# Starting the expert phase after two routed batches, with the third batch's row buffer moved inside the similarity scores and the batch pipeline reordered

A Trainium2 kernel in raw Bass, reviewed for correctness before it was run.

## The reference

~~~python
import numpy as np
import jax
import jax.numpy as jnp
def _softmax(x, axis=-1):
    return jax.nn.softmax(x, axis=axis)
def _gelu(x):
    return jax.nn.gelu(x, approximate=True)
def _silu(x):
    return jax.nn.silu(x)
def _sigmoid(x):
    return jax.nn.sigmoid(x)
def _layernorm(x, axis=-1, eps=1e-05):
    m = jnp.mean(x, axis=axis, keepdims=True)
    v = jnp.var(x, axis=axis, keepdims=True)
    return (x - m) / jnp.sqrt(v + eps)
def _scatter_add(tgt, idx, src, axis=0):
    return tgt.at[idx].add(src)
def _segment_sum(src, seg, n):
    return jax.ops.segment_sum(src, seg, n)
kernel_name = 'mk_flamingo_gated_d1_seqx_r4_f5b802'
def setup_inputs(seed: int=0):
    np.random.seed(seed)
    _w = jnp.asarray
    def _rec_inputs():
        import jax
        import jax.numpy as jnp
        _rk = jax.random.key(seed)
        x = 0.5 + 0.2887 * jax.random.normal(jax.random.fold_in(_rk, 1), (4, 512, 512), jnp.float32)
        _lenS = 512 - jax.random.randint(jax.random.fold_in(_rk, 7), (4,), 0, max(1, 512 // 4) + 1, jnp.int32)
        _lenS2 = 512 - jax.random.randint(jax.random.fold_in(_rk, 8), (4,), 0, max(1, 512 // 4) + 1, jnp.int32)
        _ctx_512P = jax.random.normal(jax.random.fold_in(_rk, 11), (4, 16, 128), jnp.float32)
        _ctx_512c = jax.random.dirichlet(jax.random.fold_in(_rk, 511), 0.3 * jnp.ones((16,), jnp.float32), (4, 512))
        _ctx_512t = jnp.einsum('bsk,bkd->bsd', _ctx_512c, _ctx_512P)
        _ctx_512t = _ctx_512t * jax.lax.rsqrt(jnp.mean(jnp.square(_ctx_512t)) + 1e-12) * 0.953939
        ctx_512 = -0.000392918 + 0.999932 * (_ctx_512t + 0.3 * jax.random.normal(jax.random.fold_in(_rk, 611), (4, 512, 128), jnp.float32))
        _g = jax.random.normal(jax.random.fold_in(_rk, 9001), (2, 1), jnp.float32)
        _g = jnp.sign(_g) * jnp.maximum(jnp.abs(_g), 1.0) + (_g == 0) * 1.0
        g_xattn = _g[0]
        g_ffn = _g[1]
        return (x, ctx_512, g_xattn, g_ffn)
    x, ctx_512, g_xattn, g_ffn = _rec_inputs()
    def _L0_xattn_setup():
        import jax, jax.numpy as jnp
        import numpy as np
        B, N, D = (16, 512, 128)
        H = 4
        TOP_K_RATIO = 0.3
        key = jax.random.key(seed)
        k1, k2, k3, k4 = jax.random.split(key, 4)
        h = jax.random.normal(k1, (B, N, D), dtype=jnp.float32)
        adj_raw = jax.random.uniform(k2, (B, N, N), dtype=jnp.float32)
        lim = 1.0 / np.sqrt(D)
        Wq = jax.random.uniform(k3, (D, D), minval=-lim, maxval=lim, dtype=jnp.float32)
        Wk = jax.random.uniform(k4, (D, D), minval=-lim, maxval=lim, dtype=jnp.float32)
        gamma_raw = jnp.float32(-0.85)
        return {'h': h, 'adj_raw': adj_raw, 'Wq': Wq, 'Wk': Wk, 'gamma_raw': gamma_raw}
    _L0_xattn_all = _L0_xattn_setup()
    _L0_xattn_in = {k: v for k, v in _L0_xattn_all.items() if k in ('Wq', 'Wk', 'gamma_raw')}
    del _L0_xattn_all
    def _L0_ffn_setup():
        import jax, jax.numpy as jnp
        import numpy as np
        NUM_ACT = 2
        key = jax.random.key(seed)
        k1, k2, k3, k4, k5 = jax.random.split(key, 5)
        B, S, D, I, E = (4, 128, 512, 1024, 8)
        x = jax.random.normal(k1, (B, S, D), dtype=jnp.float32)
        gate_w = jax.random.normal(k2, (E, D), dtype=jnp.float32) * 0.02
        w1 = jax.random.normal(k3, (E, I, D), dtype=jnp.float32) * 0.02
        w2 = jax.random.normal(k4, (E, D, I), dtype=jnp.float32) * 0.02
        w3 = jax.random.normal(k5, (E, I, D), dtype=jnp.float32) * 0.02
        return {'x': x, 'gate_w': gate_w, 'w1': w1, 'w2': w2, 'w3': w3}
    _L0_ffn_all = _L0_ffn_setup()
    _L0_ffn_in = {k: v for k, v in _L0_ffn_all.items() if k in ('gate_w', 'w1', 'w2', 'w3')}
    del _L0_ffn_all
    return {'x': x, 'ctx_512': ctx_512, 'g_xattn': g_xattn, 'g_ffn': g_ffn, 'L0_xattn_Wq': _L0_xattn_in['Wq'], 'L0_xattn_Wk': _L0_xattn_in['Wk'], 'L0_xattn_gamma_raw': _L0_xattn_in['gamma_raw'], 'L0_ffn_gate_w': _L0_ffn_in['gate_w'], 'L0_ffn_w1': _L0_ffn_in['w1'], 'L0_ffn_w2': _L0_ffn_in['w2'], 'L0_ffn_w3': _L0_ffn_in['w3']}
def reference(x, ctx_512, g_xattn, g_ffn, L0_xattn_Wq, L0_xattn_Wk, L0_xattn_gamma_raw, L0_ffn_gate_w, L0_ffn_w1, L0_ffn_w2, L0_ffn_w3):
    import jax
    import jax.numpy as jnp
    def _L0_xattn_ref(h, adj_raw, Wq, Wk, gamma_raw):
        import jax, jax.numpy as jnp
        import numpy as np
        B, N, D = (16, 512, 128)
        H = 4
        TOP_K_RATIO = 0.3
        b, n, dm = h.shape
        d = dm // H
        Q = (h @ Wq.T).reshape(b, n, H, d).transpose(0, 2, 1, 3)
        K = (h @ Wk.T).reshape(b, n, H, d).transpose(0, 2, 1, 3)
        sim = jnp.einsum('bhnd,bhmd->bnm', Q, K) / (jnp.sqrt(jnp.float32(d)) * H)
        k = max(1, int(n * TOP_K_RATIO))
        topk_vals = jax.lax.top_k(sim, k)[0]
        threshold = topk_vals[:, :, -1:]
        sparse_mask = (sim >= threshold).astype(sim.dtype)
        A_learned = jax.nn.sigmoid(sim) * sparse_mask
        A_learned = (A_learned + jnp.swapaxes(A_learned, -1, -2)) * 0.5
        gamma = jax.nn.sigmoid(gamma_raw)
        return (1.0 - gamma) * adj_raw + gamma * A_learned
    def _L0_ffn_ref(x, gate_w, w1, w2, w3):
        import jax, jax.numpy as jnp
        import numpy as np
        NUM_ACT = 2
        B, S, D = x.shape
        xt = x.reshape(-1, D)
        scores = jnp.einsum('ti,ei->te', xt, gate_w)
        probs = jax.nn.softmax(scores, axis=-1)
        expert_weights, expert_indices = jax.lax.top_k(probs, NUM_ACT)
        expert_weights = expert_weights / expert_weights.sum(axis=-1, keepdims=True)
        x1 = jax.nn.silu(jnp.einsum('ti,eoi->teo', xt, w1))
        x3 = jnp.einsum('ti,eoi->teo', xt, w3)
        expert_outs_all = jnp.einsum('teo,eio->tei', x1 * x3, w2)
        sel = jnp.take_along_axis(expert_outs_all, expert_indices[:, :, None], axis=1)
        out = jnp.einsum('tai,ta->ti', sel, expert_weights)
        return out.reshape(B, S, D)
    x = x + jnp.tanh(g_xattn[0]) * _L0_xattn_ref(ctx_512, _layernorm(x, axis=-1), L0_xattn_Wq, L0_xattn_Wk, L0_xattn_gamma_raw)
    x = x + jnp.tanh(g_ffn[0]) * _L0_ffn_ref(_layernorm(x, axis=-1), L0_ffn_gate_w, L0_ffn_w1, L0_ffn_w2, L0_ffn_w3)
    return x
_drawn_inputs = setup_inputs
def setup_inputs(seed=0):
    import zlib
    import numpy as np
    out = dict(_drawn_inputs(seed))
    spreads = {}
    factors = {}
    for name, (base, spread) in spreads.items():
        noise = np.random.default_rng([zlib.crc32(name.encode()), seed]).standard_normal(out[name].shape)
        drawn = base * np.exp(spread * noise) if base else spread * noise
        out[name] = jnp.asarray(drawn.astype(out[name].dtype))
    for name, factor in factors.items():
        out[name] = (out[name] * factor).astype(out[name].dtype)
    return out
~~~

## The kernel before

This version passed the check below.

Parts that the change does not touch are left out, as marked.

~~~python
from contextlib import ExitStack
import concourse.bass as bass
from concourse import mybir
F32 = mybir.dt.float32
F32R = mybir.dt.float32r
BF16 = mybir.dt.bfloat16
I8 = mybir.dt.int8
I32 = mybir.dt.int32
U32 = mybir.dt.uint32
ALU = mybir.AluOpType
ACT = mybir.ActivationFunctionType
AX = mybir.AxisListType
P = 128
B, N, D = 4, 512, 512
TOKENS = B * N
TB = N // P
TILES = B * TB
HALF = TILES // 2
KTH = int(N * 0.3)
SIM_SCALE = 1.0 / (32.0 ** 0.5 * 4.0)
EPS = 1e-5
XBUFS = 3
A_ON_VECTOR = (3,)
EARLY = 2
E, I = 8, 1024
DC = D // P
IC = I // P
COLS = 512
REGION = TOKENS + P
META = D
ROW = D + E + 1
GROUPS, OPS, OPW = 3, 4, 1024
SEARCH = 4
ON_VECTOR = 2
WINDOW = 8
AIM = KTH - (WINDOW + 1) / 2
ON_POOL = 12
BIG = 3.0e38
W2_BY_ACT = 3
MOST_BLOCKS = 2 * TOKENS // P + E
def build(nc, x, ctxT, wqT, wkT, gateT, weights, gains, out):
    routed = nc.dram_tensor("routed", (E * REGION, ROW), F32).ap()
    x_tiles = x.rearrange("(b i p) d -> b p i d", p=P, i=TB)
    out_tiles = out[0:TOKENS, :].rearrange("(b i p) d -> b p i d", p=P, i=TB)
    w_groups = weights.rearrange("e p (q n) -> e q p n", q=GROUPS)
    stack = ExitStack()
    with stack:
        def sb(name, shape, dt=F32, on=stack):
            return on.enter_context(nc.sbuf_tensor(name, shape, dt))
        def sem(name):
            return stack.enter_context(nc.semaphore(name))
        raw = sb("raw", [P, GROUPS, OPS * OPW])
        w_hi = [sb(f"w{q}_hi", [P, OPS, OPW], F32R) for q in range(2)]
        w_lo = [sb(f"w{q}_lo", [P, OPS, OPW], F32R) for q in range(2)]
        ident = sb("ident", [P, P])
        meta_next = sb("meta_next", [P, E])
# ... lines 57 to 64 left out
        table = sb("table", [1, 5 * E], I32)
        pad = sb("pad", [P, ROW])
        part1 = ExitStack()
        S = sb("S", [P, TILES, N], F32, part1)
        work = sb("work", [P, 4096 + TB * ROW + 2 * D], F32, part1)
        xb_own = sb("xb_own", [P, XBUFS - 1, TB, D], F32, part1)
        rows_own = sb("rows_own", [P, TB, ROW], F32, part1)
        wq = sb("wq", [P, P], F32, part1)
        wk = sb("wk", [P, P], F32, part1)
# ... lines 74 to 81 left out
        sim_stats = sb("sim_stats", [P, B, TB, 6], F32, part1)
        sim_mv = sb("sim_mv", [P, TILES, 2], F32, part1)
        sim_sd = sb("sim_sd", [P, TILES], F32, part1)
        half_pow = sb("half_pow", [P, TILES], F32, part1)
        rsqrt_pow = sb("rsqrt_pow", [P, TB], F32, part1)
        low = sb("low", [P, TILES, 2], F32, part1)
        high = sb("high", [P, TILES, 2], F32, part1)
        probe = sb("probe", [P, TILES, 2], F32, part1)
        act_sum = sb("act_sum", [P, TILES], F32, part1)
        is_low = sb("is_low", [P, HALF, 2], I32, part1)
        is_high = sb("is_high", [P, HALF, 2], I32, part1)
        in_window = sb("in_window", [P, TILES], I32, part1)
        span = sb("span", [P, HALF, 2], F32, part1)
        frac = sb("frac", [P, HALF], F32, part1)
        inv = sb("inv", [P, HALF], F32, part1)
        count = sb("count", [P, TILES], F32, part1)
        top8 = sb("top8", [P, TILES, 8], F32, part1)
        rank8 = sb("rank8", [P, TILES, 8], F32, part1)
        pick = sb("pick", [P, TILES, 8], F32, part1)
        thr = sb("thr", [P, TILES], F32, part1)
        settled = sb("settled", [P, 1], F32, part1)
        settled_i = sb("settled_i", [P, 1], I32, part1)
# ... lines 104 to 124 left out
        place = sb("place", [P, TB, E], F32, part1)
        place_of = sb("place_of", [P, TB, 2, E], F32, part1)
        place_f = sb("place_f", [P, TB, 2], F32, part1)
        place_i = sb("place_i", [P, B, TB, 2], I32, part1)
        token_no = sb("token_no", [P, TILES], I32, part1)
        early_i = sb("early_i", [P, 1], I32, part1)
        blk_i = sb("blk_i", [P, E], I32, part1)
        blk_j = sb("blk_j", [P, E], I32, part1)
        blk_f = sb("blk_f", [P, E], F32, part1)
        blk_1 = sb("blk_1", [P, E], F32, part1)
        table_f = sb("table_f", [P, 5 * E], F32, part1)
        part1.close()
        xtile = sb("xtile", [P, ROW])
        xT_hi = sb("xT_hi", [P, DC, P], F32R)
        xT_lo = sb("xT_lo", [P, DC, P], F32R)
        hT_hi = sb("hT_hi", [P, 2, COLS], F32R)
        hT_lo = sb("hT_lo", [P, 2, COLS], F32R)
        act_g = sb("act_g", [P, 2, COLS])
        h = sb("h", [P, 2, COLS])
        y = sb("y", [P, D])
        w_hi.append(sb("w2_hi", [P, OPS, OPW], F32R))
        w_lo.append(sb("w2_lo", [P, OPS, OPW], F32R))
        ctx_sb = work[:, 0:2048].rearrange("p (b n) -> p b n", b=B)
        QT, KT = ([work[:, first + 512 * k:first + 512 * (k + 1)] for k in range(2)] for first in (3072, 4096))
        flags = [work[:, 3072 + 256 * k:3328 + 256 * k].bitcast(BF16) for k in range(ON_VECTOR)]
        signs = [work[:, 3840 + 128 * k:3968 + 128 * k].bitcast(I8) for k in range(2 * (HALF - ON_VECTOR))]
        IN_WORK = (4096 + TB * ROW + 2 * D) // N
        masked = [work[:, N * k:N * (k + 1)] for k in range(IN_WORK)]
        masked += [rows_own[:, :, :].rearrange("p i n -> p (i n)")[:, N * k:N * (k + 1)] for k in range(TILES - IN_WORK)]
        below = [raw[:, 2, TB * D + 128 * k:TB * D + 128 * (k + 1)].bitcast(I8) for k in range(TILES)]
        left_over = masked[TILES - 1]
        A = [work[:, 2048 * k:2048 * (k + 1)].rearrange("p (i n) -> p i n", i=TB) for k in range(2)]
        rows = [rows_own, work[:, 4096:4096 + TB * ROW].rearrange("p (i n) -> p i n", i=TB),
                S[:, :, :].rearrange("p t n -> p (t n)")[:, 0:TB * ROW].rearrange("p (i n) -> p i n", i=TB), rows_own]
        xfT = [work[:, 4096 + TB * ROW + D * k:4096 + TB * ROW + D * (k + 1)] for k in range(2)]
        xb = [xb_own[:, k, :, :] for k in range(XBUFS - 1)] + [raw[:, 2, 0:TB * D].rearrange("p (i n) -> p i n", i=TB)]
        bank = [stack.enter_context(nc.psum_tensor(f"bank{k}", [P, COLS], F32)) for k in range(8)]
        GATE, UP, Y_BANK, X_BANK = (0, 2), (1, 3), 7, 6
        H_BANK = (4, 5)
        scores_ps = bank[6][:, 0:TB * E].rearrange("p (i e) -> p i e", e=E)
        rank_ps = bank[7][:, 0:TB * E].rearrange("p (i e) -> p i e", e=E)
        early_ps = bank[7][:, TB * E:TB * E + 1]
        total_ps = bank[0][:, 0:E]
        settled_ps = bank[6][0:1, 64:65]
        wqk_in, gate_in, gain_in_s = sem("wqk_in"), sem("gate_in"), sem("gain_in_s")
        ctx_in = [sem(f"ctx_in{b}") for b in range(B)]
        x_in = [sem(f"x_in{k}") for k in range(XBUFS)]
        raw_in = [sem(f"raw_in{q}") for q in range(GROUPS)]
        raw_in_0 = [sem(f"raw_in_0_{q}") for q in range(GROUPS)]
        consts = sem("consts")
        qk_mm, qk_out, sim_mm, sim_out = sem("qk_mm"), sem("qk_out"), sem("sim_mm"), sem("sim_out")
        sim_moments, sd_set = sem("sim_moments"), sem("sd_set")
        probe_set = [sem("probe_set0"), sem("probe_set1")]
        act_counted = [sem("act_counted0"), sem("act_counted1")]
        probe_final, flagged, masked_own, masked_pool = sem("probe_final"), sem("flagged"), sem("masked_own"), sem("masked_pool")
        top8_set, all_counted = sem("top8_set"), sem("all_counted")
        settled_set, settled_mm, thr_set = sem("settled_set"), sem("settled_mm"), sem("thr_set")
        gains_act, gains_set = sem("gains_act"), sem("gains_set")
        ln1_stats, ln2_stats, base_set = sem("ln1_stats"), sem("ln2_stats"), sem("base_set")
        ln1_set, ln2_set, pads_in = sem("ln1_set"), sem("ln2_set"), sem("pads_in")
        sig_set, A_set, AA_mm, x1_set = sem("sig_set"), sem("A_set"), sem("AA_mm"), sem("x1_set")
        x1_stored = [sem(f"x1_stored{k}") for k in range(XBUFS)]
        rows_set, xfT_mm, xfT_out, scores_mm = sem("rows_set"), sem("xfT_mm"), sem("xfT_out"), sem("scores_mm")
        lead_set, share_set, mask_set, rank_mm = sem("lead_set"), sem("share_set"), sem("mask_set"), sem("rank_mm")
        place_set, routed_in, total_mm = sem("place_set"), [sem(f"routed_in{b}") for b in range(B)], sem("total_mm")
        early_set, first_pads_in = sem("early_set"), sem("first_pads_in")
        table_set, pool_step = sem("table_set"), sem("pool_step")
# ... lines 192 to 195 left out
        gate_mm, up_mm = [sem("gate_mm0"), sem("gate_mm1")], [sem("up_mm0"), sem("up_mm1")]
        silu_set, h_set = [sem("silu_set0"), sem("silu_set1")], [sem("h_set0"), sem("h_set1")]
        hT_mm, hhi_set = [sem("hT_mm0"), sem("hT_mm1")], [sem("hhi_set0"), sem("hhi_set1")]
        hT_set = [sem("hT_set0"), sem("hT_set1")]
        y_mm, y_set, y_added = sem("y_mm"), sem("y_set"), sem("y_added")
        def entry(eng, row, e, least, most):
            return eng.value_load(table[0:1, bass.ds(e + row * E, 1)], min_val=least, max_val=most)
        def blocks(eng, e):
            first = entry(eng, 0, e, 0, MOST_BLOCKS - 1)
            end = entry(eng, 1, e, 1, MOST_BLOCKS)
            return eng.Fori(first, end)
        block = stack.enter_context(nc.Block())
        @block.sync
        def _(sp):
            sp.dma_start(wq[:, :], wqT).then_inc(wqk_in, 16)
            sp.dma_start(wk[:, :], wkT).then_inc(wqk_in, 16)
            for b in range(B):
                sp.dma_start(ctx_sb[:, b, :], ctxT[:, b, :]).then_inc(ctx_in[b], 16)
            for b in range(XBUFS):
                sp.dma_start(xb[b][:, :, :], x_tiles[b]).then_inc(x_in[b], 16)
            sp.dma_start(gate_w[:, :, :], gateT).then_inc(gate_in, 16)
            for q in range(2):
                sp.dma_start(raw[:, q, :], w_groups[0, q]).then_inc(raw_in_0[q], 16)
            for b in range(B):
                k = b % XBUFS
                sp.wait_ge(x1_set, TB * (b + 1))
                sp.dma_start(out_tiles[b], xb[k][:, :, :]).then_inc(x1_stored[k], 16)
                if b + XBUFS < B:
                    sp.wait_ge(x1_stored[k], 16)
                    sp.wait_ge(rows_set, TB * (b + 1))
                    sp.dma_start(xb[k][:, :, :], x_tiles[b + XBUFS]).then_inc(x_in[k], 16)
            sp.wait_ge(early_set, 1)
            early = sp.value_load(early_blocks[0:1, 0:1], min_val=0, max_val=TOKENS // P)
            for b in range(B - 1):
                sp.wait_ge(routed_in[b], 16 * 2 * TB)
            def fill_up(e, done):
                at = entry(sp, 4, e, 0, E * REGION - P)
                sp.dma_start(routed[bass.ds(at, P), :], pad[:, :]).then_inc(done, 16)
            with sp.If(early < 1):
                sp.wait_ge(table_set, 1)
                fill_up(0, first_pads_in)
                sp.wait_ge(first_pads_in, 16)
                sp.wait_ge(routed_in[B - 1], 16 * 2 * TB)
            with sp.Else():
                sp.nop()
            sp.dma_start(xtile[:, :], routed[0:P, :]).then_inc(xtile_in, 16)
            sp.wait_ge(x1_stored[XBUFS - 1], 16)
            sp.dma_start(raw[:, 2, :], w_groups[0, 2]).then_inc(raw_in_0[2], 16)
            sp.wait_ge(table_set, 1)
            sp.wait_ge(xtile_in, 16)
            with sp.Fori(0, E) as e:
                fill_up(e, pads_in)
                first = entry(sp, 0, e, 0, MOST_BLOCKS - 1)
                some = entry(sp, 3, e, 1, REGION // P)
                with sp.Fori(0, some) as j:
                    with sp.If(first + j >= 1):
                        sp.wait_ge(pads_in, e * 16 + 16)
                        sp.wait_ge(routed_in[B - 1], 16 * 2 * TB)
                        sp.wait_ge(xtile_free, first + j)
                        sp.dma_start(xtile[:, :], routed[bass.ds(e * REGION + j * P, P), :]).then_inc(xtile_in, 16)
                    with sp.Else():
                        sp.nop()
            end = sp.value_load(table[0:1, 2 * E - 1:2 * E], min_val=1, max_val=MOST_BLOCKS)
            sp.wait_ge(xtile_free, end)
            sp.dma_start(xtile[:, :], routed[0:P, :]).then_inc(xtile_in, 16)
        @block.gpsimd
        def _(pool):
            nc.gpsimd.memset(half_pow[:, :], 0.5)
            nc.gpsimd.memset(rsqrt_pow[:, :], -0.5)
            nc.gpsimd.memset(ident[:, :], 0.0)
            nc.gpsimd.memset(no_shift[:, :], 0)
            nc.gpsimd.memset(upper[:, :], 1.0)
            nc.gpsimd.memset(ones_b[:, :], 1.0)
            nc.gpsimd.memset(ones_f[:, :], 1.0)
            nc.gpsimd.memset(pad[:, :], 0.0)
            nc.gpsimd.memset(before[:, 0, :], 0.0)
            nc.gpsimd.iota(rank8[:, :, :], [[0, TILES], [1, 8]], 1, 0, allow_small_or_imprecise_dtypes=True)
            nc.gpsimd.iota(expert_no[:, :, :, :], [[0, 2 * TB], [1, E]], 0, 0, allow_small_or_imprecise_dtypes=True)
            nc.gpsimd.iota(region_row[:, :, :], [[0, TB], [REGION, E]], 0, 0, allow_small_or_imprecise_dtypes=True)
            nc.gpsimd.iota(token_no[:, :], [[P, TILES]], 0, 1)
            pool.drain()
            nc.gpsimd.affine_select(out=ident[:, :], in_=ident[:, :], compare_op=ALU.not_equal, fill=1.0,
                                    base=0, pattern=[[-1, P]], channel_multiplier=1)
            nc.gpsimd.affine_select(out=upper[:, :], in_=upper[:, :], compare_op=ALU.is_gt, fill=0.0,
                                    base=0, pattern=[[1, P]], channel_multiplier=-1)
            nc.gpsimd.iota(pad[:, ROW - 1:ROW].bitcast(I32), [[0, 1]], TOKENS, 1)
            pool.drain()
            nc.gpsimd.memset(small[:, 0:1], 0.0).then_inc(consts, 1)
            pool.wait_ge(consts, 1)
            pool.dma_start(out[TOKENS:TOKENS + P, :], pad[:, 0:D]).then_inc(y_added, 16)
            for half in range(2):
# ... lines 287 to 303 left out
            def route(b):
                pool.wait_ge(place_set, b + 1)
                for i in range(TB):
                    for k in range(2):
                        nc.gpsimd.indirect_dma_start(
                            routed, bass.IndirectOffsetOnAxis(ap=place_i[:, b, i, k:k + 1], axis=0),
                            rows[b][:, i, :], None, bounds_check=E * REGION - 1, oob_is_err=True,
                        ).then_inc(routed_in[b], 16)
            pool.wait_ge(gains_set, 1)
            for b in range(EARLY):
# ... lines 314 to 337 left out
            pool.wait_ge(y_added, 16)
            for k in range(XBUFS):
                pool.wait_ge(x1_stored[k], 16 * len(range(k, B, XBUFS)))
            def add_blocks(e):
                with blocks(pool, e) as g:
# ... lines 343 to 368 left out
        def _(pe):
# ... lines 370 to 386 left out
            nc.tensor.matmul(settled_ps, ones_f[:, :], settled[:, :], start=True, stop=True).then_inc(settled_mm, 1)
            def add_transposed(b, tiles):
                At = A[b % 2]
                pe.wait_ge(A_set, b + 1)
                for i in tiles:
                    if b > 0:
# ... lines 393 to 396 left out
                        last.then_inc(AA_mm, 1)
                        continue
                    nc.tensor.matmul(bank[i][:, :], ident[:, :], At[:, i, :], start=True, stop=False)
                    for j in range(TB):
                        last = nc.tensor.matmul(bank[i][:, j * P:(j + 1) * P], At[:, j, i * P:(i + 1) * P],
                                                ident[:, :], start=False, stop=(j == TB - 1))
                    last.then_inc(AA_mm, 1)
            def scores(b):
                if b == 0:
                    pe.wait_ge(gate_in, 16)
                def transpose_tile(i):
                    pe.wait_ge(rows_set, TB * b + i + 1)
                    if TB * b + i >= 2:
                        pe.wait_ge(xfT_out, TB * b + i - 1)
                    for c in range(DC):
                        last = nc.tensor.transpose(bank[4 + i % 2][:, c * P:(c + 1) * P], rows[b][:, i, c * P:(c + 1) * P], ident[:, :])
                    last.then_inc(xfT_mm, 1)
                transpose_tile(0)
                for i in range(TB):
                    if i + 1 < TB:
                        transpose_tile(i + 1)
                    pe.wait_ge(xfT_out, TB * b + i + 1)
                    for c in range(DC):
                        last = nc.tensor.matmul(scores_ps[:, i, :], xfT[i % 2][:, c * P:(c + 1) * P], gate_w[:, c, :],
                                                start=(c == 0), stop=(c == DC - 1))
                    last.then_inc(scores_mm, 1)
            def ranks(b):
                pe.wait_ge(mask_set, b + 1)
                for i in range(TB):
                    nc.tensor.matmul(rank_ps[:, i, :], upper[:, :], mask[:, i, :], start=True, stop=False)
                    for j in range(i):
                        nc.tensor.matmul(rank_ps[:, i, :], ones_b[:, :], mask[:, j, :], start=False, stop=False)
                    last = nc.tensor.matmul(rank_ps[:, i, :], ones_b[:, :], before[:, b, :], start=False, stop=True)
                if b == B - 2:
                    last = nc.tensor.matmul(early_ps, ones_b[:, :], before[:, b + 1, 0:1], start=True, stop=True)
                last.then_inc(rank_mm, 1)
            add_transposed(0, range(TB))
            add_transposed(1, range(TB))
            scores(0)
            for b in range(1, B):
                if b + 1 < B:
                    add_transposed(b + 1, range(TB // 2))
                ranks(b - 1)
                if b + 1 < B:
                    add_transposed(b + 1, range(TB // 2, TB))
                scores(b)
            pe.wait_ge(mask_set, B)
            nc.tensor.matmul(total_ps, ones_b[:, :], before[:, B, :], start=True, stop=True).then_inc(total_mm, 1)
            ranks(B - 1)
            def three(out_ap, hi, lo, hi_w, lo_w, start, stop):
                nc.tensor.matmul(out_ap, hi, hi_w, start=start, stop=False)
                nc.tensor.matmul(out_ap, lo, hi_w, start=False, stop=False)
                return nc.tensor.matmul(out_ap, hi, lo_w, start=False, stop=stop)
            def transpose_x(n):
                pe.wait_ge(xtile_in, n * 16)
                for c in range(DC):
                    last = nc.tensor.transpose(bank[X_BANK][:, c * P:(c + 1) * P], xtile[:, c * P:(c + 1) * P], ident[:, :])
                last.then_inc(xT_mm, 1)
            def first_layer(s, which, c):
                into = (GATE if which == 0 else UP)[s]
                cols = slice(which * COLS, (which + 1) * COLS)
                last = three(bank[into][:, :], xT_hi[:, c, :], xT_lo[:, c, :], w_hi[s][:, c, cols], w_lo[s][:, c, cols],
                             c == 0, c == DC - 1)
                if c == DC - 1:
                    last.then_inc((gate_mm if which == 0 else up_mm)[s], 1)
            def transpose_h(s):
                for c in range(DC):
                    last = nc.tensor.transpose(bank[H_BANK[s]][:, c * P:(c + 1) * P], h[:, s, c * P:(c + 1) * P], ident[:, :])
                last.then_inc(hT_mm[s], 1)
            def second_layer(chunks):
                for k in chunks:
                    s, cols = k // DC, slice(k % DC * P, (k % DC + 1) * P)
                    w_cols = slice(k % 2 * COLS, (k % 2 + 1) * COLS)
                    last = three(bank[Y_BANK][:, :], hT_hi[:, s, cols], hT_lo[:, s, cols], w_hi[2][:, k // 2, w_cols],
                                 w_lo[2][:, k // 2, w_cols], k == 0, k == IC - 1)
                return last
            transpose_x(1)
            pe.wait_ge(table_set, 1)
            with pe.Fori(0, E) as e:
# ... lines 476 to 510 left out
        def _(act):
# ... lines 512 to 543 left out
                for j in steps:
                    nc.scalar.activation(w_hi[q][:, j, :], raw[:, q, j * OPW:(j + 1) * OPW], ACT.Copy).then_inc(hi_set[q], 1)
            act.wait_ge(raw_in_0[0], 16)
            split_high(0, range(OPS))
            act.wait_ge(probe_final, 1)
            for t in range(ON_POOL // 2):
                act.wait_ge(masked_pool, t + 1)
                count_masked(t)
            for t in range(ON_POOL, TILES):
                act.wait_ge(masked_own, t - ON_POOL + 1)
                count_masked(t)
            for t in range(ON_POOL // 2, ON_POOL):
                act.wait_ge(masked_pool, t + 1)
                last = count_masked(t)
            last.then_inc(all_counted, 1)
            def sigmoids(b):
                if b >= 2:
                    act.wait_ge(AA_mm, TB * (b - 1))
                    act.wait_ge(x1_set, TB * (b - 2) + 1)
                act.wait_ge(top8_set, TILES // 2)
                act.wait_ge(all_counted, 1)
                nc.scalar.activation(A[b % 2], S[:, b * TB:(b + 1) * TB, :], ACT.Sigmoid, scale=SIM_SCALE).then_inc(sig_set, 1)
            def xfT_copies(b):
                for i in range(TB):
                    act.wait_ge(xfT_mm, TB * b + i + 1)
                    if TB * b + i >= 2:
                        act.wait_ge(scores_mm, TB * b + i - 1)
                    nc.scalar.activation(xfT[i % 2], bank[4 + i % 2][:, :], ACT.Copy).then_inc(xfT_out, 1)
            def normal_rows(b):
                act.wait_ge(ln2_set, b + 1)
                if b < 2:
                    act.wait_ge(thr_set, 1)
                if b == 2:
                    act.wait_ge(A_set, 2)
                if b == 3:
                    act.wait_ge(routed_in[0], 16 * 2 * TB)
                for i in range(TB):
                    nc.scalar.activation(rows[b][:, i, 0:D], xb[b % XBUFS][:, i, :], ACT.Identity, bias=ln_o[:, 1, b, i:i + 1],
                                         scale=ln_r[:, 1, b, i:i + 1]).then_inc(rows_set, 1)
            def late_base(b):
                act.wait_ge(ln1_set, b + 1)
                for i in range(TB):
                    nc.scalar.activation(xb[b % XBUFS][:, i, :], xb[b % XBUFS][:, i, :], ACT.Identity,
                                         bias=ln_o[:, 0, b, i:i + 1], scale=ln_s[:, b, i:i + 1]).then_inc(base_set, 1)
            def shares(b):
                act.wait_ge(lead_set, b + 1)
                nc.scalar.activation(share[:, :, :], lead[:, :, :], ACT.Sigmoid).then_inc(share_set, 1)
            sigmoids(0)
            sigmoids(1)
            act.wait_ge(raw_in_0[1], 16)
            split_high(1, range(OPS))
            sigmoids(2)
            normal_rows(0)
            xfT_copies(0)
            for b in range(1, B):
                if b + 2 < B:
                    sigmoids(b + 2)
                shares(b - 1)
                normal_rows(b)
                xfT_copies(b)
                if b == 1:
                    late_base(2)
                    late_base(3)
            shares(B - 1)
            nc.scalar.preload_act_table(ACT.Silu)
            act.wait_ge(total_mm, 1)
            act.wait_ge(routed_in[1], 16 * 2 * TB)
            def x_high(n):
                act.wait_ge(xT_mm, n)
                nc.scalar.activation(xT_hi[:, :, :], bank[X_BANK][:, :].rearrange("p (c n) -> p c n", c=DC), ACT.Copy).then_inc(xhi_set, 1)
            def silu(s, nth):
                act.wait_ge(gate_mm[s], nth)
                nc.scalar.activation(act_g[:, s, :], bank[GATE[s]][:, :], ACT.Silu).then_inc(silu_set[s], 1)
            def h_high(s, nth):
                act.wait_ge(hT_mm[s], nth)
                nc.scalar.activation(hT_hi[:, s, :], bank[H_BANK[s]][:, :], ACT.Copy).then_inc(hhi_set[s], 1)
            x_high(1)
            act.wait_ge(raw_in_0[2], 16)
            split_high(2, range(OPS))
            act.wait_ge(table_set, 1)
            with act.Fori(0, E) as e:
                change = entry(act, 2, e, 0, 1 << 20)
                arrived = act.snap(e * 16 + 16)
                with blocks(act, e) as g:
                    nth = act.snap(g + 1)
                    silu(0, nth)
                    silu(1, nth)
                    h_high(0, nth)
                    x_high(nth + 1)
                    h_high(1, nth)
                    with act.If(g == change):
                        act.wait_ge(up_mm[0], nth)
                        act.wait_ge(raw_in[0], arrived)
                        split_high(0, range(OPS))
                        act.wait_ge(up_mm[1], nth)
                        act.wait_ge(raw_in[1], arrived)
# ... lines 640 to 647 left out
        def _(dve):
            V = nc.vector
            def stats(k, b, done):
                for i in range(TB):
                    V.bn_stats(ln_stats[:, i, :], xb[b % XBUFS][:, i, :])
                dve.drain()
                for i in range(TB):
# ... lines 655 to 657 left out
            def x_stats(b):
                dve.wait_ge(x_in[b % XBUFS], 16 * (b // XBUFS + 1))
                stats(0, b, ln1_stats)
            V.memset(low[:, :, 1], 360.0)
# ... lines 662 to 726 left out
            dve.drain()
            for t in range(TILES):
                V.tensor_scalar(masked[t], S[:, t, :], probe[:, t, 0:1], -BIG, ALU.is_ge, ALU.mult).then_inc(flagged, 1)
            dve.drain()
            for t in range(ON_POOL, TILES):
                V.tensor_tensor(masked[t], masked[t], S[:, t, :], ALU.add).then_inc(masked_own, 1)
            for t in range(TILES):
                if t < ON_POOL:
                    dve.wait_ge(masked_pool, t + 1)
# ... lines 736 to 740 left out
            dve.drain()
            V.tensor_tensor(pick[:, :, :], rank8[:, :, :], count[:, :].unsqueeze(2).to_broadcast([P, TILES, 8]), ALU.is_equal)
            dve.drain()
            V.tensor_reduce(settled[:, :], pick[:, :, :], AX.XY, ALU.add).then_inc(settled_set, 1)
# ... lines 745 to 752 left out
            with dve.If(rows_settled < TOKENS):
                with dve.Fori(0, TILES) as t:
                    V.tensor_copy(left_over, S[:, bass.ds(t, 1), :].squeeze(1))
                    dve.drain()
# ... lines 757 to 770 left out
            def mask_A(b):
                dve.wait_ge(sig_set, b + 1)
                for i in range(TB):
                    t = b * TB + i
                    last = V.scalar_tensor_tensor(A[b % 2][:, i, :], S[:, t, :], thr[:, t:t + 1], A[b % 2][:, i, :],
                                                  ALU.is_ge, ALU.mult)
                last.then_inc(A_set, 1)
            def add_A(b):
                if b in A_ON_VECTOR:
                    dve.drain()
                    for i in range(TB):
                        dve.wait_ge(base_set, TB * b + i + 1)
                        V.scalar_tensor_tensor(xb[b % XBUFS][:, i, :], A[b % 2][:, i, :], c2, xb[b % XBUFS][:, i, :],
                                               ALU.mult, ALU.add)
                    dve.drain()
            def x1(b):
                add_A(b)
                for i in range(TB):
                    dve.wait_ge(AA_mm, TB * b + i + 1)
                    dve.wait_ge(base_set, TB * b + i + 1)
                    V.scalar_tensor_tensor(xb[b % XBUFS][:, i, :], bank[i][:, :], c2, xb[b % XBUFS][:, i, :],
                                           ALU.mult, ALU.add).then_inc(x1_set, 1)
                dve.drain()
                stats(1, b, ln2_stats)
            def choose(b):
# ... lines 796 to 818 left out
                    V.tensor_tensor(table_f[:, 4 * E:5 * E], total_ps, region_row[:, 0, :], ALU.add)
                    V.tensor_scalar(blk_f[:, :], total_ps, float(P - 1), None, ALU.add)
                dve.wait_ge(share_set, b + 1)
                V.tensor_scalar(share[:, :, :], share[:, :, :], tanh_f, None, ALU.mult)
                dve.drain()
                V.tensor_tensor(weighed[:, :, :, :], chosen[:, :, :, :], share[:, :, :].unsqueeze(3).to_broadcast([P, TB, 2, E]), ALU.mult)
                if last_one:
                    V.tensor_copy(blk_i[:, :], blk_f[:, :])
                dve.drain()
                V.tensor_tensor(rows[b][:, :, META:META + E], weighed[:, :, 0, :], weighed[:, :, 1, :], ALU.add)
                V.tensor_copy(rows[b][:, :, ROW - 1].bitcast(I32), token_no[:, b * TB:(b + 1) * TB])
                if last_one:
                    V.tensor_single_scalar(blk_j[:, :], blk_i[:, :], 7, ALU.logical_shift_right)
                dve.wait_ge(rank_mm, b + 1)
                V.tensor_tensor(place[:, :, :], rank_ps, region_row[:, :, :], ALU.add)
                dve.drain()
                V.tensor_tensor(place_of[:, :, :, :], chosen[:, :, :, :], place[:, :, :].unsqueeze(2).to_broadcast([P, TB, 2, E]), ALU.mult)
                if last_one:
                    V.tensor_copy(blk_f[:, :], blk_j[:, :])
                dve.drain()
                V.tensor_reduce(place_f[:, :, :], place_of[:, :, :, :], AX.X, ALU.add)
                if last_one:
                    V.tensor_scalar(table_f[:, 3 * E:4 * E], blk_f[:, :], 1.0, None, ALU.max)
                dve.drain()
                V.tensor_copy(place_i[:, b, :, :], place_f[:, :, :]).then_inc(place_set, 1)
                if last_one:
                    V.tensor_tensor_scan(table_f[:, E:2 * E], blk_1[:, :], table_f[:, 3 * E:4 * E], 0.0, ALU.mult, ALU.add)
                    dve.drain()
                    V.tensor_tensor(table_f[:, 0:E], table_f[:, E:2 * E], table_f[:, 3 * E:4 * E], ALU.subtract)
                    V.tensor_scalar(table_f[:, 2 * E:3 * E - 1], table_f[:, E:2 * E - 1], -1.0, None, ALU.add)
                    V.memset(table_f[:, 3 * E - 1:3 * E], float(1 << 16))
                    dve.drain()
                    V.tensor_copy(table[0:1, :], table_f[0:1, :]).then_inc(table_set, 1)
                if b == B - 2:
                    V.tensor_copy(early_i[:, :], early_ps)
                    dve.drain()
                    V.tensor_single_scalar(early_blocks[:, :], early_i[:, :], 7, ALU.logical_shift_right).then_inc(early_set, 1)
            def split_low(q, n, steps):
                for j in steps:
                    dve.wait_ge(hi_set[q], (n - 1) * OPS + j + 1)
                    V.tensor_tensor(w_lo[q][:, j, :], raw[:, q, j * OPW:(j + 1) * OPW], w_hi[q][:, j, :].bitcast(F32),
                                    ALU.subtract).then_inc(lo_set[q], 1)
            mask_A(0)
            mask_A(1)
            x_stats(2)
            x1(0)
            mask_A(2)
            x1(1)
            choose(0)
            x_stats(3)
            mask_A(3)
            for b in range(2, B):
                x1(b)
                choose(b - 1)
            choose(B - 1)
            V.memset(small[:, 5:6], 0.0).then_inc(y_out, 1)
            def x_low(n):
                dve.wait_ge(xhi_set, n)
                V.tensor_copy(meta_next[:, :], xtile[:, META:META + E])
                V.tensor_copy(token_next[:, :], xtile[:, ROW - 1:ROW].bitcast(I32)).then_inc(xtile_free, 1)
                V.tensor_tensor(xT_lo[:, :, :], bank[X_BANK][:, :].rearrange("p (c n) -> p c n", c=DC), xT_hi[:, :, :].bitcast(F32),
                                ALU.subtract).then_inc(xT_set, 1)
            def take_meta():
                dve.drain()
                V.tensor_copy(meta_now[:, :], meta_next[:, :])
                V.tensor_copy(token_now[:, :], token_next[:, :])
                dve.drain()
            def product(s, nth):
                dve.wait_ge(silu_set[s], nth)
                dve.wait_ge(up_mm[s], nth)
                V.tensor_tensor(h[:, s, :], bank[UP[s]][:, :], act_g[:, s, :], ALU.mult).then_inc(h_set[s], 1)
            def h_low(s, nth):
                dve.wait_ge(hhi_set[s], nth)
                V.tensor_tensor(hT_lo[:, s, :], bank[H_BANK[s]][:, :], hT_hi[:, s, :].bitcast(F32), ALU.subtract).then_inc(hT_set[s], 1)
            x_low(1)
            take_meta()
            split_low(2, 1, range(OPS))
            with dve.Fori(0, E) as e:
                change = entry(dve, 2, e, 0, 1 << 20)
                after = dve.snap(e + 2)
                with blocks(dve, e) as g:
                    nth = dve.snap(g + 1)
                    product(0, nth)
                    h_low(0, nth)
                    product(1, nth)
                    x_low(nth + 1)
                    h_low(1, nth)
                    with dve.If(g == change):
# ... lines 907 to 920 left out
def kernel(x, ctx_512, g_xattn, g_ffn, L0_xattn_Wq, L0_xattn_Wk, L0_xattn_gamma_raw, L0_ffn_gate_w,
# ... lines 922 to 940 left out
    aps = [nc.dram_tensor(k, a.shape, mybir.dt.from_np(a.dtype), kind="ExternalInput").ap() for k, a in arrays.items()]
    out = nc.dram_tensor("out", (TOKENS + P, D), F32, kind="ExternalOutput").ap()
# ... lines 943 to 946 left out
~~~

## The change

The change lets the first expert tile load as soon as batches 0 and 1 have been routed, provided expert 0 already owns a full block of 128 rows; otherwise it takes the slow path as before. To make room, batch 2's row buffer moves from the front of `S` to its end, clear of `xtile` and the first transposed activations. The vector, scalar and tensor engines are reordered so that `choose(1)` runs before `x1(2)`. New waits protect the moved buffer (`A_set`) and the reuse of `raw[:, 2, :]` (`rows_set`).

~~~diff
--- before.py
+++ after.py
@@ -19,8 +19,9 @@
 KTH = int(N * 0.3)
 SIM_SCALE = 1.0 / (32.0 ** 0.5 * 4.0)
 EPS = 1e-5
 XBUFS = 3
+SOON = 2
 A_ON_VECTOR = (3,)
 EARLY = 2
 E, I = 8, 1024
 DC = D // P
@@ -154,9 +155,9 @@
         below = [raw[:, 2, TB * D + 128 * k:TB * D + 128 * (k + 1)].bitcast(I8) for k in range(TILES)]
         left_over = masked[TILES - 1]
         A = [work[:, 2048 * k:2048 * (k + 1)].rearrange("p (i n) -> p i n", i=TB) for k in range(2)]
         rows = [rows_own, work[:, 4096:4096 + TB * ROW].rearrange("p (i n) -> p i n", i=TB),
-                S[:, :, :].rearrange("p t n -> p (t n)")[:, 0:TB * ROW].rearrange("p (i n) -> p i n", i=TB), rows_own]
+                S[:, :, :].rearrange("p t n -> p (t n)")[:, TILES * N - TB * ROW:].rearrange("p (i n) -> p i n", i=TB), rows_own]
         xfT = [work[:, 4096 + TB * ROW + D * k:4096 + TB * ROW + D * (k + 1)] for k in range(2)]
         xb = [xb_own[:, k, :, :] for k in range(XBUFS - 1)] + [raw[:, 2, 0:TB * D].rearrange("p (i n) -> p i n", i=TB)]
         bank = [stack.enter_context(nc.psum_tensor(f"bank{k}", [P, COLS], F32)) for k in range(8)]
         GATE, UP, Y_BANK, X_BANK = (0, 2), (1, 3), 7, 6
@@ -225,22 +226,24 @@
                     sp.wait_ge(rows_set, TB * (b + 1))
                     sp.dma_start(xb[k][:, :, :], x_tiles[b + XBUFS]).then_inc(x_in[k], 16)
             sp.wait_ge(early_set, 1)
             early = sp.value_load(early_blocks[0:1, 0:1], min_val=0, max_val=TOKENS // P)
-            for b in range(B - 1):
+            for b in range(SOON):
                 sp.wait_ge(routed_in[b], 16 * 2 * TB)
             def fill_up(e, done):
                 at = entry(sp, 4, e, 0, E * REGION - P)
                 sp.dma_start(routed[bass.ds(at, P), :], pad[:, :]).then_inc(done, 16)
             with sp.If(early < 1):
                 sp.wait_ge(table_set, 1)
                 fill_up(0, first_pads_in)
                 sp.wait_ge(first_pads_in, 16)
-                sp.wait_ge(routed_in[B - 1], 16 * 2 * TB)
+                for b in range(SOON, B):
+                    sp.wait_ge(routed_in[b], 16 * 2 * TB)
             with sp.Else():
                 sp.nop()
             sp.dma_start(xtile[:, :], routed[0:P, :]).then_inc(xtile_in, 16)
             sp.wait_ge(x1_stored[XBUFS - 1], 16)
+            sp.wait_ge(rows_set, TB * XBUFS)
             sp.dma_start(raw[:, 2, :], w_groups[0, 2]).then_inc(raw_in_0[2], 16)
             sp.wait_ge(table_set, 1)
             sp.wait_ge(xtile_in, 16)
             with sp.Fori(0, E) as e:
@@ -249,9 +252,10 @@
                 some = entry(sp, 3, e, 1, REGION // P)
                 with sp.Fori(0, some) as j:
                     with sp.If(first + j >= 1):
                         sp.wait_ge(pads_in, e * 16 + 16)
-                        sp.wait_ge(routed_in[B - 1], 16 * 2 * TB)
+                        for b in range(SOON, B):
+                            sp.wait_ge(routed_in[b], 16 * 2 * TB)
                         sp.wait_ge(xtile_free, first + j)
                         sp.dma_start(xtile[:, :], routed[bass.ds(e * REGION + j * P, P), :]).then_inc(xtile_in, 16)
                     with sp.Else():
                         sp.nop()
@@ -426,21 +430,23 @@
                     nc.tensor.matmul(rank_ps[:, i, :], upper[:, :], mask[:, i, :], start=True, stop=False)
                     for j in range(i):
                         nc.tensor.matmul(rank_ps[:, i, :], ones_b[:, :], mask[:, j, :], start=False, stop=False)
                     last = nc.tensor.matmul(rank_ps[:, i, :], ones_b[:, :], before[:, b, :], start=False, stop=True)
-                if b == B - 2:
+                if b == SOON - 1:
                     last = nc.tensor.matmul(early_ps, ones_b[:, :], before[:, b + 1, 0:1], start=True, stop=True)
                 last.then_inc(rank_mm, 1)
             add_transposed(0, range(TB))
             add_transposed(1, range(TB))
             scores(0)
-            for b in range(1, B):
-                if b + 1 < B:
-                    add_transposed(b + 1, range(TB // 2))
-                ranks(b - 1)
-                if b + 1 < B:
-                    add_transposed(b + 1, range(TB // 2, TB))
-                scores(b)
+            add_transposed(2, range(TB // 2))
+            ranks(0)
+            add_transposed(2, range(TB // 2, TB))
+            scores(1)
+            ranks(1)
+            add_transposed(3, range(TB))
+            scores(2)
+            ranks(2)
+            scores(3)
             pe.wait_ge(mask_set, B)
             nc.tensor.matmul(total_ps, ones_b[:, :], before[:, B, :], start=True, stop=True).then_inc(total_mm, 1)
             ranks(B - 1)
             def three(out_ap, hi, lo, hi_w, lo_w, start, stop):
@@ -573,9 +579,9 @@
                 act.wait_ge(ln2_set, b + 1)
                 if b < 2:
                     act.wait_ge(thr_set, 1)
                 if b == 2:
-                    act.wait_ge(A_set, 2)
+                    act.wait_ge(A_set, B)
                 if b == 3:
                     act.wait_ge(routed_in[0], 16 * 2 * TB)
                 for i in range(TB):
                     nc.scalar.activation(rows[b][:, i, 0:D], xb[b % XBUFS][:, i, :], ACT.Identity, bias=ln_o[:, 1, b, i:i + 1],
@@ -594,17 +600,17 @@
             split_high(1, range(OPS))
             sigmoids(2)
             normal_rows(0)
             xfT_copies(0)
+            sigmoids(3)
             for b in range(1, B):
-                if b + 2 < B:
-                    sigmoids(b + 2)
                 shares(b - 1)
+                if b == 2:
+                    late_base(3)
                 normal_rows(b)
-                xfT_copies(b)
                 if b == 1:
                     late_base(2)
-                    late_base(3)
+                xfT_copies(b)
             shares(B - 1)
             nc.scalar.preload_act_table(ACT.Silu)
             act.wait_ge(total_mm, 1)
             act.wait_ge(routed_in[1], 16 * 2 * TB)
@@ -848,9 +854,9 @@
                     V.tensor_scalar(table_f[:, 2 * E:3 * E - 1], table_f[:, E:2 * E - 1], -1.0, None, ALU.add)
                     V.memset(table_f[:, 3 * E - 1:3 * E], float(1 << 16))
                     dve.drain()
                     V.tensor_copy(table[0:1, :], table_f[0:1, :]).then_inc(table_set, 1)
-                if b == B - 2:
+                if b == SOON - 1:
                     V.tensor_copy(early_i[:, :], early_ps)
                     dve.drain()
                     V.tensor_single_scalar(early_blocks[:, :], early_i[:, :], 7, ALU.logical_shift_right).then_inc(early_set, 1)
             def split_low(q, n, steps):
@@ -866,12 +872,13 @@
             x1(1)
             choose(0)
             x_stats(3)
             mask_A(3)
-            for b in range(2, B):
-                x1(b)
-                choose(b - 1)
-            choose(B - 1)
+            choose(1)
+            x1(2)
+            x1(3)
+            choose(2)
+            choose(3)
             V.memset(small[:, 5:6], 0.0).then_inc(y_out, 1)
             def x_low(n):
                 dve.wait_ge(xhi_set, n)
                 V.tensor_copy(meta_next[:, :], xtile[:, META:META + E])
~~~

## The check

The check is the build for the chip, then a run in the instruction-level simulator with its race detector on. The run must end, and the outputs must be finite and agree with the reference within bounds. The ways it can end:

A. it passes
B. a data race: two accesses to the same memory (SBUF, PSUM or DRAM) that nothing orders, a PSUM bank conflict among them
C. a semaphore race: a wait that different increments can meet, or an increment or clear that is not ordered with a wait and can change what the wait sees
D. deadlock or hang: instructions wait on each other for ever, whether the build finds the cycle, the simulator stops, or the run times out
E. NaN or inf turns up in an output or on the way
F. wrong values: finite, but they differ from the reference by more than the check allows
G. a read of memory that was never written or still holds another tile's data, or an access out of bounds
H. the build refuses the kernel: no space, an operand or instruction that the hardware rules do not allow, or a check of the builder such as low-precision accumulation
I. the chip stops the program with an error

## The review, before the run

**Queue order.**
- DVE now runs `choose(1)`, `x1(2)`, `x1(3)`, `choose(2)`, `choose(3)`.
- `choose(1)` needs `scores(1)`, `shares(1)` and `ranks(1)`. PE issues `ranks(1)` before `add_transposed(3, ...)`, which itself needs `x1(2)`. No cycle.
- `normal_rows(2)` waits `A_set` 4. placeholder
- `late_base(3)` precedes `normal_rows(2)` on ACT and needs `ln1_set` 4, from `x_stats(3)`. `x1(3)` then has `base_set` 16 and `AA_mm` 16.
- The Pool lines are not shown. Any order that worked before still appears to work, since `choose(1)` waits on nothing that follows `x1(2)`.

**Semaphore counts.** `base_set` mixes early increments with ACT's. ACT's start after `normal_rows(1)`, hence after `x1(1)` saw 8. `rows_set` 12, `A_set` 4 and `x1_set` 16 are all reached.

**PSUM.**
- `early_ps` shares bank 7 with `rank_ps`. `ranks(2)` waits `mask_set` 3, set after `choose(1)` has read `early_ps` and drained.
- `scores(b)` always follows `ranks(b-1)`, so `scores_ps` is not overwritten early.
- `total_ps` in bank 0 follows `x1(3)` through `mask_set` 4.

**Early block.** `before[:, 2, 0:1]` summed over partitions counts expert 0 in 1024 tokens. About 256 are expected, so `early` is very likely at least 1 and SP takes the `Else`. Rows 0 to 127 of the region then come only from batches 0 and 1. Later routing writes other DRAM rows, as batch 3 already did without a wait.

**`raw[:, 2, :]`.** `xb[2]` is free after `x1_stored[2]` and `rows_set` 12. Safe.

**`rows[2]` against `S`.** It now covers floats 6108 to 8191 of `S`: the tail of tile 11 and tiles 12 to 15. `A_set` 4 covers the last readers. Safe.

**`rows[2]` against the second-phase buffers.** This place deserves the least trust. `part1.close()` frees `S`, and the next tensors should start at its address. In floats per partition:
- `xtile` takes 521, and `xT_hi` and `xT_lo` take 512 each.
- `hT_hi`, `hT_lo`, `act_g` and `h` take 1024 each, and `y` takes 512. The sum is 6153.
- `w2_hi` therefore occupies about 6153 to 10249, give or take alignment.

The old `rows[2]` at 0 to 2083 lay under `xtile`, `xT` and part of `hT_hi`, all protected because SP waited for `routed_in[2]` before loading `xtile`. The new one lies under the tail of `y` and about the first 2039 floats of `w2_hi`.

`w2_hi` is written by ACT in `split_high(2, range(OPS))`. Its predecessors are:
- `act.wait_ge(total_mm, 1)`, reached in the first part of `choose(3)`;
- `act.wait_ge(routed_in[1], 16 * 2 * TB)`;
- `x_high(1)`, through `xT_mm` and `xtile_in`, which SP issues after `routed_in[0]` and `routed_in[1]`;
- `raw_in_0[2]`, issued after `x1_stored[2]` and `rows_set` 12.

None carries the completion of `routed_in[2]`. SP waits for it only in the `early < 1` branch or for tiles with `first + j >= 1`.

Route 2's eight indirect DMAs read `rows[2]` after `place_set` 3. `rows_set` 12 proves that the rows were written, not that the DMAs finished reading them. The Trainium skill's DMA page makes the full completion count the order an author has.

The overlap is plausible in time too: `choose(3)` is a short chain, while Pool still has eight indirect transfers to generate. Steps 0 and 1 of `split_high(2)` can overwrite rows still being sent. ACT would need a wait on `routed_in[2]` before this split. The old SP wait supplied that order.

**Shapes and numerics.** The new slice has exactly `TB * ROW` elements, and the arithmetic is unchanged.

Chances: A 13%, B 77%, C 2%, D 3%, E 1%, F 3%, G 1%, H 0%, I 0%.

Forecast: B

## The result

The version failed with a data race.

~~~text
RaceCondition: Single-core race (core 0)
WRITE(w2_hi) without proper synchronization with prior op READ(S) that updates routed_in2 to 32, but this WRITE only waited on routed_in2 >= 0. The prior op is SDMA packets on SWDGE queue 0 (qPoolDynamic) engines 0,1,2,3,4,5,6,7,8,9,10,11,12,13,14,15 (#18 on engine 0).
Prior Instruction I-419 :  PL DMACopy out=[dt.float32@routed_set:[[521, 17408], [1, 521]]] in=[dt.float32@S_set+6108:[[8192, 128], [1, 521]], dt.int32@place_i_set+17:[[32, 128], [1, 1]], R[Pool_val_17407_417]] queue=qPoolDynamic mode=Copy oob_is_err=True cce_op=AluOpType.bypass single_packet=False ant_dge_precooked=False  update:S[routed_in2]+=16
Current Instruction I-1387 : ACT Activation wait:S[raw_in_0_2]>=16 out=[dt.float32r@w2_hi_set:[[4096, 128], [1, 1024]]] in=[dt.float32@raw_set+8192:[[12288, 128], [1, 1024]], 0, 1, 0] func=ActivationFunctionType.Copy  update:S[hi_set2]++1
~~~

## The repair

A later version passed the same check. Against the failing version:

~~~diff
--- before.py
+++ after.py
@@ -608,18 +608,19 @@
                     late_base(3)
                 normal_rows(b)
                 if b == 1:
                     late_base(2)
                 xfT_copies(b)
             shares(B - 1)
             nc.scalar.preload_act_table(ACT.Silu)
             act.wait_ge(total_mm, 1)
             act.wait_ge(routed_in[1], 16 * 2 * TB)
+            act.wait_ge(routed_in[2], 16 * 2 * TB)
             def x_high(n):
                 act.wait_ge(xT_mm, n)
                 nc.scalar.activation(xT_hi[:, :, :], bank[X_BANK][:, :].rearrange("p (c n) -> p c n", c=DC), ACT.Copy).then_inc(xhi_set, 1)
             def silu(s, nth):
                 act.wait_ge(gate_mm[s], nth)
                 nc.scalar.activation(act_g[:, s, :], bank[GATE[s]][:, :], ACT.Silu).then_inc(silu_set[s], 1)
             def h_high(s, nth):
                 act.wait_ge(hT_mm[s], nth)
                 nc.scalar.activation(hT_hi[:, s, :], bank[H_BANK[s]][:, :], ACT.Copy).then_inc(hhi_set[s], 1)
~~~

## Why

**The fault.** The change moves `rows[2]` to `[:, TILES * N - TB * ROW:]` of `S`. In the same step it shortens SP's early wait to `for b in range(SOON):`, that is, to `routed_in[0]` and `routed_in[1]`. The old wait had also covered `routed_in[2]`. It ordered every second-phase write that follows the first `xtile` load after batch 2's routing.

**The overlap.** `S` holds 16 × 512 = 8192 floats per partition. `TB * ROW` is 4 × 521 = 2084, so `rows[2]` starts at float 6108, which is the `S_set+6108` in the message. The tensors allocated after `part1.close()` sum to 521 + 512 + 512 + 4 × 1024 + 512 = 6153 floats before `w2_hi`. If they start where `S` started, `w2_hi` begins 45 floats, give or take alignment, into the first row of `rows[2]`. The message confirms that the two share bytes.

**The two accesses.**
- The prior read is a `route(2)` DMA. Its index operand is `place_i_set+17` = 2 × 8 + 0 × 2 + 1, so it is batch 2, `i` = 0, `k` = 1. It is the second of eight, and it brings `routed_in2` to 32.
- The write comes from `raw_set+8192`, which is `raw[:, 2, 0:1024]`, and fills the first 1024 floats of `w2_hi`. That is step 0 of `split_high(2, range(OPS))`.

**Why nothing orders them.** After `shares(B - 1)`, ACT waits for `total_mm`, `routed_in[1]`, `xT_mm` and `raw_in_0[2]`.
- The SP load behind `raw_in_0[2]` follows `x1_stored` and `rows_set`. `rows_set` shows that ACT wrote the activation columns of the rows. It does not show that a DMA has finished reading them.
- The wait in front of `total_mm` is `mask_set` 4, which names no routing DMA.
- In the `Else` branch SP never waits on `routed_in[2]` before this load. The words `only waited on routed_in2 >= 0` fit that branch: the other one would have waited for 128 first.

**The repair.** Its one line, `act.wait_ge(routed_in[2], 16 * 2 * TB)`, stands on ACT before `x_high(1)` and `split_high(2, ...)`. The count is 16 × 2 × 4 = 128, the full completion of all eight DMAs. Give or take alignment, step 0 covers floats 6153 to 7176 and step 1 covers 7177 to 8200, so between them they touch all four rows. A wait for 32 would therefore not have been enough.

The wait is a true order, so it cures the fault rather than silencing the check. On the lines shown it closes no cycle with `choose(2)`: the `shares(2)` which that needs comes earlier in ACT's queue. The repair changes nothing else, and it leaves SP's early `xtile` load in place.

**What is not settled.** The message proves missing order. It does not show that the write landed while a DMA was still reading, nor that any value came out wrong. By the same arithmetic the last 45 floats of `y`, give or take alignment, also lie under `rows[2]`. The writer of `y` is in lines left out, so its order is taken here from the passing run of the later version.

## On a chip

It could do harm on a chip: if ACT's split runs while Pool's indirect DMAs are still reading, batch 2 rows can go to `routed` with weight bits in place of activations, expert weights or the token number in column `ROW - 1`. That rests on the overlap in the code and on the Trainium skill's DMA page, which makes the full completion count the order an author has. How often the two would meet in time is not run.

## The review in hindsight

The forecast was right, and it named both accesses that the tool later reported. Two steps decided it. The first was summing the second-phase tensors to 6153 and setting that against 6108. The second was listing the last waits ahead of `split_high(2, range(OPS))` and asking which one carries the completion of `routed_in[2]`. The review also separated "rows written" (`rows_set` 12) from "rows read out" (`routed_in[2]`), where a quick reading could have accepted the new `rows_set` wait as cover. The wait it proposed is the one the repair added.

One small point stayed open. The review noted that `rows[2]` also lies under the tail of `y` but then argued only about `w2_hi`. The Pool order was likewise left at "appears to work", since those lines are not shown.

## What to carry to other kernels

When a buffer moves inside a region that is freed and allocated again, add up the sizes of the later tensors and find every new one that now lies over it. The waits that protected the old place need not protect the new one. When a wait is shortened, list every write it used to hold back, on every engine that reaches it through other semaphores. A semaphore that says a DMA's source was written does not free that source; a wait for the full count of every DMA that reads it does.
